# A change to a kernel

A Trainium2 kernel in raw Bass. Each change is traced through the code before it is run; then its result is given, and at the end why.

## The inputs

From the reference program:

~~~python
kernel_name = 'mk_seq_postln_d1_jaxref_r8_3d1109'
~~~

The reference program's inputs, by name, type and shape:

~~~text
L0_attn_x: float32 [4, 256, 256]
L0_attn_w_in: float32 [1280, 256]
L0_attn_w_out: float32 [256, 256]
L0_ffn_gate_w: float32 [64, 256]
L0_ffn_experts_w1: float32 [64, 176, 256]
L0_ffn_experts_w2: float32 [64, 256, 176]
L0_ffn_shared_gate_up: float32 [704, 256]
L0_ffn_shared_down: float32 [256, 352]
~~~

## The kernel

This version passes the check below. Parts that the changes do not touch are left out, as marked.

~~~python
from contextlib import ExitStack
import concourse.bass as bass
from concourse import mybir
P = 128
F32 = mybir.dt.float32
BF16 = mybir.dt.bfloat16
U32 = mybir.dt.uint32
I32 = mybir.dt.int32
ALU = mybir.AluOpType
ACT = mybir.ActivationFunctionType
AX_X = mybir.AxisListType.X
B, S, D = 4, 256, 256
T = B * S
TT = T // P
TB = S // P
DC = D // P
HEADS, HD, CHUNK = 16, 16, 64
E, I, K = 64, 176, 6
# ... lines 19 to 21 left out
UNITS = [(n, 0, T // 2) for n in range(3)] + [(n, 2 * S, 3 * S) for n in range(3)] + [(n, 3 * S, T) for n in range(3)]
RMS_EPS, LN_EPS = 1.1920928955078125e-07, 1e-5
# ... lines 24 to 32 stand in the diff
WP = 12
GROUPS = [1, 1] + [2] * 13 + [1] * 4
IA, IB = P, I - P
ODD = 64
HP = 2 * P + P
G = 4
LAG = 4
C_ID, C_TRI, C_ONE = 0, 128, 256
C_BASE = 384
C_OWN = C_BASE + E
C_IDS = C_OWN + E
C_HS = C_IDS + TT * 8
C_HX = C_HS + DC * LANE
C_TWO, C_EPS, C_RMS = C_HX + 2 * P, C_HX + 2 * P + 1, C_HX + 2 * P + 2
C_END = C_HX + 2 * P + 4
# ... lines 48 to 54 stand in the diff
    with ExitStack() as ctx:
        def sb(name, shape, dt=F32):
            return ctx.enter_context(nc.sbuf_tensor(name, shape, dt))
        def sem(name):
            return ctx.enter_context(nc.semaphore(name))
# ... lines 60 to 65 stand in the diff
        gatew = sb("gatew", [P, DC, E])
        guw = sb("guw", [P, DC, 2 * SI])
        downw = sb("downw", [P, 3, D])
        tri = sb("tri", [P, P], BF16)
        ones = sb("ones", [P, P], BF16)
# ... lines 71 to 74 left out
        av, kk, vv, gg, og = (av0, av1), (kk0, kk1), (vv0, vv1), (gg0, gg1), (og0, og1)
# ... lines 76 to 79 left out
        msq = sb("msq", [P, S])
        rsq = sb("rsq", [P, S])
# ... lines 82 to 85 left out
        x1 = sb("x1", [P, TT, XW])
        base = sb("base", [P, TT, D])
        x1T = sb("x1T", [P, DC, T])
# ... lines 89 to 100 stand in the diff
        w1s = sb("w1s", [P, WP - 4, 2 * DC * I])
        w2s = sb("w2s", [P, WP - 4, 3 * D])
        N1, N2 = 2 * DC * I, 3 * D
# ... lines 104 to 109 left out
        parts = [xtok[:].rearrange("p t d -> p (t d)"), xT[:].rearrange("p b c s -> p (b c s)"),
                 win[:].rearrange("p k c n -> p (k c n)")[:, 0:TD], hsh[:].rearrange("p n t -> p (n t)")[:, 0:TD],
                 shared_mem[:, 3 * U * D:3 * U * D + TD]]
        parts.append(parts[0])
# ... lines 114 to 119 stand in the diff
        fstd = sb("fstd", [P, TT])
        fshift = sb("fshift", [P, TT])
        cnt = sb("cnt", [P, E])
        meta = sb("meta", [1, 1], I32)
        over_w = sb("over_w", [P, TT, E])
        over_z = sb("over_z", [P, TT * K], U32)
        over_f = sb("over_f", [P, TT, K])
# ... lines 127 to 134 stand in the diff
        tri_ready = sem("tri_ready")
        q_ready = sem("q_ready")
        q_squared = sem("q_squared")
        q_copied = sem("q_copied")
        sumsq_ready = sem("sumsq_ready")
        msq_ready = sem("msq_ready")
        rsq_ready = sem("rsq_ready")
        qscale_ready = sem("qscale_ready")
        qn_ready = sem("qn_ready")
        proj_ready = sem("proj_ready")
        evac = sem("evac")
# ... lines 146 to 152 left out
        rstd_ready = sem("rstd_ready")
        x1_ready = sem("x1_ready")
# ... lines 155 to 161 stand in the diff
        rank_ready = sem("rank_ready")
        rank_used = sem("rank_used")
        slot_ready = sem("slot_ready")
# ... lines 165 to 170 left out
        sh_y_used = sem("sh_y_used")
# ... lines 172 to 181 left out
        ymm_ready = sem("ymm_ready")
# ... lines 183 to 185 left out
        over_zidx = sem("over_zidx")
# ... lines 187 to 200 left out
        out_stored = sem("out_stored")
        dstep = sem("dstep")
# ... lines 203 to 219 stand in the diff
            def load_weights(j):
                sp.dma_start(w1r[j % WP], w1[j * P:(j + 1) * P, :]).then_inc(w_ready[j % WP], 16)
                sp.dma_start(w2r[j % WP], w2[j * P:(j + 1) * P, :]).then_inc(w_ready[j % WP], 16)
# ... lines 223 to 226 left out
            for j in range(WP - 2):
                if j == WP - 4:
                    sp.wait_ge(proj_ready, 4 * B)
                load_weights(j)
            sp.wait_ge(scattered, 16 * (TT - TB) * K)
            for j in range(UP):
                if 2 * j < K:
# ... lines 234 to 248 stand in the diff
            with sp.If(over > 0):
                sp.wait_ge(ymm_ready, E // 2)
                with sp.Fori(0, E // 2) as n:
                    sp.dma_start(w1r[0], w1[bass.ds(n * P, P), :]).then_inc(over_loaded, 16)
                    sp.dma_start(w2r[0], w2[bass.ds(n * P, P), :]).then_inc(over_loaded, 16)
                    sp.wait_ge(over_ymm, 2 * TT * n + 2 * TT)
                    sp.sem_inc(sp_turn, 1)
                sp.wait_ge(routed_done, 1)
# ... lines 257 to 277 left out
        def _(pool):
            nc.gpsimd.memset(xg[:], 0.0).then_inc(zero_ready, 1)
            def gates(b):
                i = b % 2
                pool.wait_ge(evac, 5 * b + 3)
                nc.gpsimd.tensor_tensor(kk[i], kk[i], vv[i], ALU.mult).then_inc(kv_ready, 1)
                pool.wait_ge(evac, 5 * b + 5)
                nc.gpsimd.tensor_tensor(og[i], og[i], vv[i], ALU.mult).then_inc(gated_v_ready, 1)
                pool.wait_ge(qn_ready, b + 1)
                nc.gpsimd.tensor_tensor(gg[i], gg[i], qn[b], ALU.mult).then_inc(gated_q_ready, 1)
            def spread(t, k, done):
                n = t * K + k
                nc.gpsimd.indirect_dma_start(rows_dram, bass.IndirectOffsetOnAxis(ap=slot[:, n:n + 1], axis=0),
                                             x1[:, t, :], None, bounds_check=E * P - 1, oob_is_err=False
                                             ).then_inc(done, 16)
            gates(0)
            gates(1)
# ... lines 295 to 305 stand in the diff
            def put_rows(e):
                pool.wait_ge(found_ready, e // G + 1)
# ... lines 308 to 313 left out
            for u in range(U):
                pool.wait_ge(put[u], 16 * (E // U))
# ... lines 316 to 322 stand in the diff
                    nc.gpsimd.indirect_dma_start(part_dram, bass.IndirectOffsetOnAxis(ap=over_z[:, n:n + 1], axis=0),
                                                 ysb[:, 0, :], None, bounds_check=T * K - 1, oob_is_err=False
                                                 ).then_inc(over_step, 16)
                pool.wait_ge(over_step, 16 * TT * K)
                pool.wait_ge(over_added, E * (TT + 1))
            pool.sem_inc(routed_done, 1)
        @block.scalar
        def _(act):
            for b in range(B):
# ... lines 332 to 343 stand in the diff
                act.wait_ge(proj_ready, 4 * b + 1)
                nc.scalar.activation(av[b % 2][:], bank[BA][:], ACT.Sigmoid, bias=cst[:, C_TWO:C_TWO + 1]).then_inc(evac, 1)
            def keep_k(b):
                act.wait_ge(proj_ready, 4 * b + 2)
                nc.scalar.activation(kk[b % 2][:], bank[BK][:], ACT.Tanh).then_inc(evac, 1)
            def keep_v(b):
                act.wait_ge(proj_ready, 4 * b + 3)
                nc.scalar.activation(vv[b % 2][:], bank[BV][:], ACT.Copy).then_inc(evac, 1)
            def keep_g(b):
                act.wait_ge(proj_ready, 4 * b + 4)
                nc.scalar.activation(gg[b % 2][:], bank[BG][:], ACT.Sigmoid).then_inc(evac, 1)
                nc.scalar.activation(og[b % 2][:], bank[BG][:], ACT.Sigmoid, scale=-1.0).then_inc(evac, 1)
            def root(b):
                act.wait_ge(var_ready, b + 1)
                if b > 0:
                    act.wait_ge(x1_ready, b)
                nc.scalar.activation(rstd[:], mv[:, :, 1], ACT.Sqrt, bias=cst[:, C_EPS:C_EPS + 1]).then_inc(rstd_ready, 1)
            def keep_x1t(b):
                act.wait_ge(x1t_ready, b + 1)
                nc.scalar.activation(x1T[:, :, b * S:(b + 1) * S],
# ... lines 364 to 374 stand in the diff
                if n >= 2:
                    act.wait_ge(sh_h_ready, n - 1)
                w = UNITS[n][2] - UNITS[n][1]
# ... lines 378 to 416 stand in the diff
                if j >= UP:
                    act.wait_ge(ymm_ready, j - UP + 1)
                nc.scalar.activation(hT[:, j % UP, 0:HP], bank[2 + j % 2][:, 0:HP], ACT.Silu).then_inc(silu_ready, 1)
            def weigh_y(e):
                act.wait_ge(found_ready, e // G + 1)
                if e >= U:
                    act.wait_ge(put[e % U], 16 * (e // U))
                act.wait_ge(ymm_ready, e // 2 + 1)
                nc.scalar.activation(ysb[:, e % U, :], bank[4 + e % 4][:, 0:D], ACT.Copy,
                                     scale=wts[:, e:e + 1]).then_inc(y_copied, 1)
# ... lines 427 to 442 left out
            def root_f(g):
                act.wait_ge(fvar_ready, g + 1)
                nc.scalar.activation(fstd[:, g * TB:(g + 1) * TB], fmv[:, g * TB:(g + 1) * TB, 1], ACT.Sqrt,
                                     bias=cst[:, C_EPS:C_EPS + 1]).then_inc(fstd_ready, 1)
# ... lines 447 to 457 left out
        def _(pe):
            mm, tp = nc.tensor.matmul, nc.tensor.transpose
            def project(out, kind, b):
                for c2 in range(DC):
                    for c in range(DC):
                        last = mm(out[:, c2 * S:(c2 + 1) * S], win[:, kind, c, c2 * P:(c2 + 1) * P],
                                  xT[:, b, c, :], start=(c == 0), stop=(c == DC - 1))
                return last
            def sum_squares(b):
                pe.wait_ge(q_squared, b + 1)
                for c in range(DC):
                    last = mm(bank[5][b * LANE:(b + 1) * LANE, 0:S],
                              cst[:, C_HS + c * LANE:C_HS + (c + 1) * LANE],
                              sq[b][:, c * S:(c + 1) * S], start=(c == 0), stop=(c == DC - 1))
                last.then_inc(sumsq_ready, 1)
            def spread_scale(b):
                r = slice(b * LANE, (b + 1) * LANE)
                for c in range(DC):
                    last = mm(bank[QOUT[b]][:, c * S:(c + 1) * S], cst[r, C_HX + c * P:C_HX + (c + 1) * P],
                              rsq[r, :], start=True, stop=True)
                last.then_inc(qscale_ready, 1)
            def kind(b, bk, k, done):
                if b == 0:
                    pe.wait_ge(k_loaded[k], 16)
                else:
                    pe.wait_ge(evac, 5 * (b - 1) + done)
                project(bank[bk], k, b).then_inc(proj_ready, 1)
            A_KIND, K_KIND, V_KIND, G_KIND = (BA, KA, 1), (BK, KK, 2), (BV, KV, 3), (BG, KG, 5)
            def attend(b):
# ... lines 487 to 493 stand in the diff
                    for c in range(DC):
                        last = mm(bank[7][:, i * D:(i + 1) * D], yT[:, c * S + i * P:c * S + (i + 1) * P],
                                  wout[:, c, :], start=(c == 0), stop=(c == DC - 1))
                last.then_inc(attn_ready, 1)
            def turn_x1(b):
# ... lines 499 to 504 stand in the diff
                                  x1[:, b * TB + i, c * P:(c + 1) * P], ident)
                last.then_inc(x1t_ready, 1)
            def logits(b):
# ... lines 508 to 516 stand in the diff
                                  gatew[:, c, :], start=(c == 0), stop=(c == DC - 1))
                last.then_inc(logit_ready, 1)
# ... lines 519 to 533 stand in the diff
                m = SM[n]
                if part == 0:
                    if u == 0:
                        pe.wait_ge(loaded[LGU], 16)
                        pe.wait_ge(evac, 5 * (B - 1) + 2)
                    if u == 1:
                        pe.wait_ge(evac, 5 * B)
                    pe.wait_ge(x1t_copied, t1 // S)
                    if u >= 2:
                        pe.wait_ge(sh_h_ready, u - 1)
                col = part * SI + n * P
                for c in range(DC):
                    last = mm(bank[1 + 2 * part + u % 2][0:m, 0:t1 - t0], guw[:, c, col:col + m], x1T[:, c, t0:t1],
                              start=(c == 0), stop=(c == DC - 1))
                last.then_inc(sh_gu_ready, 1)
            def shared_both(u):
                shared_up(u, 0)
                shared_up(u, 1)
            def shared_down(t):
                if t == 0:
                    pe.wait_ge(loaded[LDN], 16)
                    pe.wait_ge(loaded[LDN2], 16)
                    pe.wait_ge(attn_used, B)
                    pe.wait_ge(x1t_copied, B)
                pe.wait_ge(sh_h_ready, 3 if t < 4 else 6 if t < 6 else 9)
                if t >= 2:
                    pe.wait_ge(sh_y_used, t - 1)
                for n, m in enumerate(SM):
# ... lines 562 to 625 stand in the diff
                last = mm(bank[5][:, 0:E], ones[:], mask[:, k, :], start=(k == 0), stop=(k == TT - 1))
            last.then_inc(cnt_ready, 1)
            def turn_x(j):
# ... lines 629 to 631 left out
                for i in range(2):
                    for c in range(DC):
                        last = tp(bank[j % 2][:, i * D + c * P:i * D + (c + 1) * P],
# ... lines 635 to 649 left out
            def up_rest(j):
                for c in range(DC):
                    for i in range(2):
                        w = (i * DC + c) * I
                        last = mm(bank[2 + j % 2][i * ODD:i * ODD + IB, 2 * P:3 * P], w1r[j % WP][:, w + IA:w + I],
# ... lines 655 to 692 left out
            with pe.If(over > 0):
                pe.wait_ge(y_copied, E)
                with pe.Fori(0, E // 2) as n:
                    pe.wait_ge(over_loaded, 32 * n + 32)
                    for i in range(2):
                        r = slice(i * ODD, i * ODD + IB)
                        for t in range(TT):
# ... lines 700 to 702 left out
                            for c in range(DC):
                                last = mm(bank[2][r, 2 * P:3 * P], w1r[0][:, (i * DC + c) * I + IA:(i * DC + c + 1) * I],
# ... lines 705 to 710 left out
                            last = mm(bank[6][:, 0:D], hT[r, 0, 2 * P:3 * P], w2r[0][r, 2 * D:3 * D],
                                      start=False, stop=True)
                            last.then_inc(over_ymm, 1)
        @block.vector
        def _(dve):
            v = nc.vector
            steps = [0]
            def link(ins):
                steps[0] += 1
                ins.then_inc(dstep, 1)
                dve.wait_ge(dstep, steps[0])
            v.memset(fstd[:, 1:2], 1.0).then_inc(warm, 1)
# ... lines 723 to 735 stand in the diff
            def prefix(b):
                a = av[b % 2]
                dve.wait_ge(evac, 5 * b + 1)
                link(v.tensor_scalar(a[:], a[:], 0.6, 0.9995, ALU.max, ALU.min))
                link(v.tensor_tensor_scan(pref, heads[:], a[:], 0.0, ALU.max, ALU.mult))
# ... lines 741 to 747 stand in the diff
                    link(v.tensor_tensor(kk[i], kk[i], vv[i], ALU.mult))
                link(v.scalar_tensor_tensor(wk, pref, PMIN, kk[i], ALU.min, ALU.mult))
# ... lines 750 to 756 stand in the diff
                    dve.wait_ge(evac, 5 * b + 5)
                    link(v.tensor_tensor(gg[i], gg[i], qn[b], ALU.mult))
                    link(v.tensor_tensor(og[i], og[i], vv[i], ALU.mult))
                link(v.scalar_tensor_tensor(wk, st, PMAX, gg[i], ALU.mult, ALU.mult))
                if b > 0:
                    dve.wait_ge(attn_ready, b)
# ... lines 763 to 770 stand in the diff
                for i in range(TB):
                    link(v.bn_stats(bst[:, i, :], res[:, i, :]))
                for i in range(TB):
                    ins = v.bn_aggr(mv[:, i, :], bst[:, i, :])
                ins.then_inc(var_ready, 1)
            def norm(b):
                dve.wait_ge(rstd_ready, b + 1)
                link(v.reciprocal(rstd[:], rstd[:]))
                for i in range(TB):
                    ins = v.tensor_scalar(x1[:, b * TB + i, 0:D], res[:, i, :], mv[:, i, 0:1], rstd[:, i:i + 1],
                                          ALU.subtract, ALU.mult)
                ins.then_inc(x1_ready, 1)
                dve.wait_ge(x1_ready, b + 1)
# ... lines 784 to 819 stand in the diff
                n, t0, t1 = UNITS[u]
                m = SM[n]
                dve.wait_ge(sh_gu_ready, 2 * u + 2)
                dve.wait_ge(sh_silu_ready, u + 1)
                v.tensor_tensor(hsh[0:m, n, t0:t1], sg[u % 2][0:m, 0:t1 - t0],
                                bank[3 + u % 2][0:m, 0:t1 - t0], ALU.mult).then_inc(sh_h_ready, 1)
# ... lines 826 to 870 stand in the diff
                add_shared(t)
            dve.wait_ge(cnt_ready, 1)
            link(v.tensor_scalar(cnt[:], bank[5][:, 0:E], P + 0.5, None, ALU.is_gt))
# ... lines 874 to 876 left out
            def look(g):
                u = g * G % U
                for j in range(G // 2):
                    dve.wait_ge(xg_ready[u // 2 + j], 16 * (g * G // U + 1))
                own = cst[:, C_OWN + g * G:C_OWN + (g + 1) * G]
                link(v.tensor_tensor(same[:], xg[:, u:u + G, XV:XV + 8], own[:, :, None].broadcast_to([P, G, 8]),
                                     ALU.is_equal))
                link(v.tensor_tensor(same[:], same[:], xg[:, u:u + G, XI:XI + 8], ALU.mult))
# ... lines 885 to 891 stand in the diff
                    dve.wait_ge(h_ready, j - UP + 1)
                dve.wait_ge(xt_ready, j + 1)
                v.tensor_copy(xgT[:, j % UP, :], bank[j % 2][:, 0:2 * D]).then_inc(xt_copied, 1)
            for j in range(E // 2):
                keep_x(j)
                if 2 * j % G == 0:
# ... lines 898 to 912 stand in the diff
                        v.tensor_copy(found[:, 0:1], over_w[:, 0, e]).then_inc(over_added, 1)
                        for t in range(TT):
                            dve.wait_ge(over_ymm, 2 * TT * n + i * TT + t + 1)
                            v.scalar_tensor_tensor(base[:, t, :], bank[6][:, 0:D], over_w[:, t, e], base[:, t, :],
                                                   ALU.mult, ALU.add).then_inc(over_added, 1)
            flat = base[:].rearrange("p t d -> p (t d)")
            for k in range(K - 1):
                dve.wait_ge(parts_loaded[k], 16)
                v.tensor_tensor(flat, flat, parts[k], ALU.add).then_inc(parts_used, 1)
                dve.wait_ge(parts_used, k + 1)
            def last_add(g):
# ... lines 924 to 928 left out
                for i in range(TB):
                    ins = v.bn_aggr(fmv[:, g * TB + i, :], bst[:, i, :])
# ... lines 931 to 944 left out
            v.tensor_scalar(base[:, t, :], base[:, t, :], fmv[:, t, 0:1], fstd[:, t:t + 1],
                            ALU.subtract, ALU.mult).then_inc(fin_last, 1)
def constants():
    import numpy as np
    c = np.zeros((P, C_END), np.float32)
    p = np.arange(P)
    c[:, C_ID:C_ID + P] = np.eye(P)
    c[:, C_TRI:C_TRI + P] = p[:, None] < p[None, :]
    c[:, C_ONE:C_ONE + P] = 1.0
    c[:, C_BASE:C_BASE + E] = TOP - P * np.arange(E)
    c[:, C_OWN:C_OWN + E] = TOP - P * np.arange(E) - p[:, None]
    ids = np.zeros((P, TT, 8))
    ids[:, :, 0:K] = np.arange(K) * T + p[:, None, None] * TT + np.arange(TT)[None, :, None] - MISS
    c[:, C_IDS:C_IDS + TT * 8] = ids.reshape(P, TT * 8)
    c[:, C_TWO] = 2.0
# ... lines 960 to 1000 left out
~~~

## The check

Each version is built for the chip and then run in the instruction-level simulator with its race detector on. The run must end, and the outputs must be finite and agree with the reference within bounds. A version can fail by a data race, a semaphore race, a deadlock, NaN or inf, wrong values, a read of memory that it has not written, or a refusal by the build. The simulator fills memory that was never written with NaN and refuses most reads of bytes that still belong to an earlier tile.

## Change 1, to the kernel above

~~~diff
--- before.py
+++ after.py
@@ -24,9 +24,10 @@
 W = DC * S
 LANE = 2 * HEADS
 PMIN, PMAX = 1e-6, 1e6
-XC, XV, XI, XW = D, D + E, D + E + 8, D + E + 16
+XC, XV, XI, XS, XW = D, D + E, D + E + 8, D + E + 14, D + E + 16
 TOP = 2 * E * P
 MISS = 8192.0
+CHOSEN = 1024.0
 BIG = 3.0e38
 U = 8
 UP = U // 2
@@ -48,7 +49,7 @@
 KQ, KK, KV, KA, KG = 0, 1, 2, 3, 4
 BK, BV, BA, BG = 1, 2, 3, 4
 QIN = (0, 6, 7, 4)
-QOUT = (0, 6, 7, 0)
+QOUT = (0, 0, 6, 4)
 def build(nc, x_tok, x_t, w_in, w_out, gate, w1, w2, gu, down, const, out):
     rows_dram = nc.dram_tensor("slot_rows", [E * P, XW], F32).ap()
     part_dram = nc.dram_tensor("part_rows", [T * K, D], F32).ap()
@@ -60,6 +61,7 @@
         bank = [ctx.enter_context(nc.psum_tensor(f"bank{i}", [P, 512], F32)) for i in range(8)]
         cst = sb("cst", [P, C_END])
         xtok = sb("xtok", [P, TT, D])
+        drop = sb("drop", [P, P], BF16)
         xT = sb("xT", [P, B, DC, S])
         win = sb("win", [P, 5, DC, D])
         wout = sb("wout", [P, DC, D])
@@ -89,12 +91,10 @@
         top = sb("top", [P, TB, 8])
         ntop = sb("ntop", [P, TB])
         left = sb("left", [P, TB, E])
-        lg = sb("lg", [P, TB, E])
         mask = sb("mask", [P, TT, E], BF16)
-        ex = sb("ex", [P, TB, E])
-        den = sb("den", [P, TB])
-        fits = sb("fits", [P, TT, E])
-        place_v = sb("place_v", [P, TB, E])
+        ex = sb("ex", [P, TB, K])
+        place_v = sb("place_v", [P, TT, E])
+        gap = sb("gap", [P, TB, E])
         slot = sb("slot", [P, TT * K], U32)
         sg = [sb(f"sg{i}", [P, 512]) for i in range(2)]
         hsh = sb("hsh", [P, 3, T])
@@ -114,6 +114,8 @@
         xg = sb("xg", [P, U, XW])
         same = sb("same", [P, G, 8])
         found = sb("found", [P, G])
+        share = sb("share", [P, G])
+        over_s = sb("over_s", [P, TT])
         wts = sb("wts", [P, E])
         rid = sb("rid", [P, E], U32)
         fmv = sb("fmv", [P, TT, 2])
@@ -127,8 +129,8 @@
         ident = cst[:, C_ID:C_ID + P]
         x_loaded = [sem(f"x_loaded{b}") for b in range(B)]
         k_loaded = [sem(f"k_loaded{i}") for i in range(5)]
-        loaded = [sem(f"loaded{i}") for i in range(7)]
-        LX, LWOUT, LGATE, LGU, LDN, LCST, LDN2 = range(7)
+        loaded = [sem(f"loaded{i}") for i in range(8)]
+        LX, LWOUT, LGATE, LGU, LDN, LCST, LDN2, LX0 = range(8)
         warm = sem("warm")
         zero_ready = sem("zero_ready")
         rows_zeroed = sem("rows_zeroed")
@@ -155,7 +157,6 @@
         x1t_ready = sem("x1t_ready")
         x1t_copied = sem("x1t_copied")
         logit_ready = sem("logit_ready")
-        logit_copied = sem("logit_copied")
         ntop_ready = sem("ntop_ready")
         exp_ready = sem("exp_ready")
         mask_ready = sem("mask_ready")
@@ -203,17 +204,19 @@
         block = ctx.enter_context(nc.Block())
         @block.sync
         def _(sp):
-            for kind in (KQ, KA, KK, KV, KG):
+            for kind in (KA, KK, KQ, KV, KG):
                 sp.dma_start(win[:, kind], w_in[kind].rearrange("p (c n) -> p c n", c=DC)).then_inc(k_loaded[kind], 16)
-                if kind == KQ:
+                if kind == KK:
                     sp.dma_start(cst[:], const).then_inc(loaded[LCST], 16)
+            tokens = x_tok.rearrange("(t p) d -> p t d", p=P)
             sp.dma_start(wout[:], w_out.rearrange("(c p) n -> p c n", p=P)).then_inc(loaded[LWOUT], 16)
-            sp.dma_start(xtok[:], x_tok.rearrange("(t p) d -> p t d", p=P)).then_inc(loaded[LX], 16)
+            sp.dma_start(xtok[:, 0:TB], tokens[:, 0:TB]).then_inc(loaded[LX0], 16)
             sp.dma_start(gatew[:], gate.rearrange("(c p) n -> p c n", p=P)).then_inc(loaded[LGATE], 16)
             sp.wait_ge(zero_ready, 1)
             sp.dma_start(rows_dram.rearrange("(p n u) w -> p n (u w)", p=P, u=U),
                          xg[:].rearrange("p u w -> p (u w)")[:, None, :].broadcast_to([P, E // U, U * XW])
                          ).then_inc(rows_zeroed, 16)
+            sp.dma_start(xtok[:, TB:TT], tokens[:, TB:TT]).then_inc(loaded[LX], 16)
             sp.dma_start(guw[:], gu.rearrange("(c p) n -> p c n", p=P)).then_inc(loaded[LGU], 16)
             sp.dma_start(downw[:, 0:2, :], down[0:2 * P].rearrange("(c p) n -> p c n", p=P)).then_inc(loaded[LDN], 16)
             sp.dma_start(downw[0:SM[2], 2, :], down[2 * P:SI]).then_inc(loaded[LDN2], 16)
@@ -234,15 +237,15 @@
                     for k in range(2 * j, 2 * j + 2):
                         sp.wait_ge(last_scattered[k], 16 * TB)
                 load_rows(j)
-            sp.wait_ge(sh_y_used, TT)
-            for j in range(WP - 2, WP):
-                load_weights(j)
             for j in range(UP, E // 2):
                 sp.wait_ge(xt_ready, j - UP + 1)
                 sp.wait_ge(found_ready, (2 * (j - UP) + 1) // G + 1)
                 load_rows(j)
-                if WP <= j + 2 < E // 2:
-                    sp.wait_ge(ymm_ready, j + 2 - WP + 1)
+                if WP - 2 <= j + 2 < E // 2:
+                    if j + 2 < WP:
+                        sp.wait_ge(sh_y_used, TT)
+                    else:
+                        sp.wait_ge(ymm_ready, j + 2 - WP + 1)
                     load_weights(j + 2)
             sp.wait_ge(meta_ready, 1)
             over = sp.value_load(meta[0:1, 0:1], min_val=0, max_val=1)
@@ -295,11 +298,11 @@
             pool.wait_ge(rows_zeroed, 16)
             for t in range(TT - TB):
                 pool.wait_ge(slot_ready, t // TB + 1)
+                pool.wait_ge(exp_ready, t // TB + 1)
                 for k in range(K):
                     spread(t, k, scattered)
-                if t == 0:
-                    gates(2)
             pool.wait_ge(slot_ready, B)
+            pool.wait_ge(exp_ready, B)
             for k in range(K):
                 for t in range(TT - TB, TT):
                     spread(t, k, last_scattered[k])
@@ -316,7 +319,7 @@
             pool.wait_ge(meta_ready, 1)
             over = pool.value_load(meta[0:1, 0:1], min_val=0, max_val=1)
             with pool.If(over > 0):
-                pool.wait_ge(over_zidx, 5)
+                pool.wait_ge(over_zidx, 7)
                 nc.gpsimd.memset(ysb[:, 0, :], 0.0).then_inc(over_zero, 1)
                 pool.wait_ge(over_zero, 1)
                 for n in range(TT * K):
@@ -332,12 +335,13 @@
                 act.dma_start(xT[:, b], x_t[b].rearrange("p (c t) -> p c t", c=DC)).then_inc(x_loaded[b], 16)
             act.wait_ge(warm, 1)
             nc.scalar.activation(fstd[:, 0:1], fstd[:, 1:2], ACT.Sqrt)
-            for b in range(B):
+            def square_q(b):
                 act.wait_ge(q_copied, b + 1)
                 nc.scalar.activation(sq[b], qn[b], ACT.Square).then_inc(q_squared, 1)
-            act.wait_ge(loaded[LCST], 16)
-            act.wait_ge(sumsq_ready, B)
-            nc.scalar.activation(msq[:], bank[5][:, 0:S], ACT.Sqrt, bias=cst[:, C_RMS:C_RMS + 1]).then_inc(msq_ready, 1)
+            def root_q(r, n):
+                act.wait_ge(loaded[LCST], 16)
+                act.wait_ge(sumsq_ready, n)
+                nc.scalar.activation(msq[r, :], bank[5][r, 0:S], ACT.Sqrt, bias=cst[r, C_RMS:C_RMS + 1]).then_inc(msq_ready, 1)
             def keep_a(b):
                 if b >= 2:
                     act.wait_ge(y_ready, b - 1)
@@ -364,11 +368,12 @@
                                      bank[6][:].rearrange("p (c t) -> p c t", c=DC), ACT.Copy).then_inc(x1t_copied, 1)
             def power(b):
                 act.wait_ge(ntop_ready, b + 1)
-                if b > 0:
-                    act.wait_ge(slot_ready, b)
-                for i in range(TB):
-                    nc.scalar.activation(ex[:, i, :], lg[:, i, :], ACT.Exp,
-                                         bias=ntop[:, i:i + 1]).then_inc(exp_ready, 1)
+                for i in range(TB):
+                    t = b * TB + i
+                    nc.scalar.activation(x1[:, t, XC:XC + E], bank[5][:, i * E:(i + 1) * E], ACT.Exp, bias=ntop[:, i:i + 1])
+                    ins = nc.scalar.activation(ex[:, i, :], top[:, i, 0:K], ACT.Exp, bias=ntop[:, i:i + 1],
+                                               accum_out=x1[:, t, XS:XS + 1])
+                ins.then_inc(exp_ready, 1)
             def shared_gate(n):
                 m = SM[n % 3]
                 act.wait_ge(sh_gu_ready, 2 * n + 1)
@@ -378,39 +383,32 @@
                 nc.scalar.activation(sg[n % 2][0:m, 0:w], bank[1 + n % 2][0:m, 0:w], ACT.Silu).then_inc(sh_silu_ready, 1)
             keep_a(0)
             keep_k(0)
+            square_q(0)
             keep_v(0)
             keep_g(0)
+            root_q(slice(0, LANE), 1)
+            for b in range(1, B):
+                square_q(b)
+            root_q(slice(0, P), B)
+            root(0)
             keep_a(1)
             keep_k(1)
-            root(0)
+            keep_x1t(0)
             keep_v(1)
             keep_g(1)
-            keep_x1t(0)
             power(0)
-            keep_a(2)
-            keep_k(2)
-            keep_v(2)
-            keep_g(2)
-            keep_a(3)
-            root(1)
-            keep_k(3)
-            keep_v(3)
-            keep_x1t(1)
-            power(1)
-            keep_g(3)
-            shared_gate(0)
-            root(2)
-            shared_gate(1)
-            keep_x1t(2)
-            power(2)
-            shared_gate(2)
-            shared_gate(3)
-            shared_gate(4)
-            root(3)
-            shared_gate(5)
-            keep_x1t(3)
-            power(3)
-            for n in range(6, 9):
+            for b in (1, 2):
+                keep_a(b + 1)
+                root(b)
+                keep_k(b + 1)
+                keep_x1t(b)
+                keep_v(b + 1)
+                keep_g(b + 1)
+                power(b)
+            root(B - 1)
+            keep_x1t(B - 1)
+            power(B - 1)
+            for n in range(9):
                 shared_gate(n)
             def silu(j):
                 act.wait_ge(h_ready, j + 1)
@@ -487,7 +485,7 @@
                 pe.wait_ge(y_ready, b + 1)
                 if b == 0:
                     pe.wait_ge(loaded[LWOUT], 16)
-                    pe.wait_ge(qn_ready, 3)
+                    pe.wait_ge(q_copied, 3)
                 else:
                     pe.wait_ge(attn_used, b)
                 for i in range(TB):
@@ -499,6 +497,8 @@
                 pe.wait_ge(x1_ready, b + 1)
                 if b > 0:
                     pe.wait_ge(x1t_copied, b)
+                else:
+                    pe.wait_ge(qn_ready, 3)
                 for i in range(TB):
                     for c in range(DC):
                         last = tp(bank[6][:, c * S + i * P:c * S + (i + 1) * P],
@@ -508,9 +508,9 @@
                 pe.wait_ge(x1t_copied, b + 1)
                 if b == 0:
                     pe.wait_ge(loaded[LGATE], 16)
-                    pe.wait_ge(msq_ready, 1)
+                    pe.wait_ge(msq_ready, 2)
                 else:
-                    pe.wait_ge(logit_copied, b)
+                    pe.wait_ge(exp_ready, b)
                 for i in range(TB):
                     for c in range(DC):
                         last = mm(bank[5][:, i * E:(i + 1) * E], x1T[:, c, b * S + i * P:b * S + (i + 1) * P],
@@ -519,15 +519,17 @@
             def ranks(b):
                 pe.wait_ge(mask_ready, b + 1)
                 if b == 0:
-                    pe.wait_ge(tri_ready, 2)
+                    pe.wait_ge(tri_ready, 3)
+                    pe.wait_ge(qn_ready, 2)
                 else:
                     pe.wait_ge(rank_used, b)
                 for i in range(TB):
                     tile = b * TB + i
                     o = bank[0][:, i * E:(i + 1) * E]
-                    last = mm(o, tri[:], mask[:, tile, :], start=True, stop=(tile == 0))
+                    mm(o, tri[:], mask[:, tile, :], start=True, stop=False)
                     for k in range(tile):
-                        last = mm(o, ones[:], mask[:, k, :], start=False, stop=(k == tile - 1))
+                        mm(o, ones[:], mask[:, k, :], start=False, stop=False)
+                    last = mm(o, drop[:], mask[:, tile, :], start=False, stop=True)
                 last.then_inc(rank_ready, 1)
             def shared_up(u, part):
                 n, t0, t1 = UNITS[u]
@@ -562,64 +564,61 @@
                     last = mm(bank[6 + t % 2][:, 0:D], hsh[0:m, n, t * P:(t + 1) * P], downw[0:m, n, :],
                               start=(n == 0), stop=(n == 2))
                 last.then_inc(sh_y_ready, 1)
-            pe.wait_ge(k_loaded[KQ], 16)
-            for b in range(B):
+            def queries(b):
+                if b == 0:
+                    pe.wait_ge(k_loaded[KQ], 16)
                 pe.wait_ge(x_loaded[b], 16)
+                if b == B - 1:
+                    pe.wait_ge(evac, 5)
                 project(bank[QIN[b]], KQ, b).then_inc(q_ready, 1)
+            pe.wait_ge(x_loaded[0], 16)
+            kind(0, *A_KIND)
+            kind(0, *K_KIND)
+            queries(0)
+            kind(0, *V_KIND)
+            kind(0, *G_KIND)
             pe.wait_ge(loaded[LCST], 16)
-            for b in range(B - 1):
+            sum_squares(0)
+            queries(1)
+            pe.wait_ge(rsq_ready, 1)
+            pe.wait_ge(q_copied, 1)
+            spread_scale(0)
+            queries(2)
+            queries(3)
+            for b in range(1, B):
                 sum_squares(b)
-            kind(0, *A_KIND)
-            sum_squares(B - 1)
-            kind(0, *K_KIND)
-            kind(0, *V_KIND)
+            attend(0)
+            pe.wait_ge(rsq_ready, 2)
+            pe.wait_ge(qn_ready, 1)
             pe.wait_ge(q_copied, B)
-            kind(0, *G_KIND)
-            pe.wait_ge(rsq_ready, 1)
-            for b in range(B - 1):
+            for b in range(1, B):
                 spread_scale(b)
             kind(1, *A_KIND)
             kind(1, *K_KIND)
-            pe.wait_ge(qn_ready, 1)
-            spread_scale(B - 1)
-            attend(0)
+            turn_x1(0)
             kind(1, *V_KIND)
+            logits(0)
+            pe.wait_ge(qn_ready, B)
             kind(1, *G_KIND)
-            turn_x1(0)
-            logits(0)
-            kind(2, *A_KIND)
             ranks(0)
-            kind(2, *K_KIND)
-            kind(2, *V_KIND)
-            kind(2, *G_KIND)
-            kind(3, *A_KIND)
-            attend(1)
-            kind(3, *K_KIND)
-            kind(3, *V_KIND)
-            turn_x1(1)
-            logits(1)
-            kind(3, *G_KIND)
-            ranks(1)
+            for b in (1, 2):
+                kind(b + 1, *A_KIND)
+                attend(b)
+                kind(b + 1, *K_KIND)
+                turn_x1(b)
+                kind(b + 1, *V_KIND)
+                logits(b)
+                kind(b + 1, *G_KIND)
+                ranks(b)
             shared_both(0)
-            attend(2)
+            attend(B - 1)
             shared_both(1)
-            turn_x1(2)
-            logits(2)
-            shared_up(2, 0)
-            ranks(2)
-            shared_up(2, 1)
-            shared_both(3)
-            attend(3)
-            shared_both(4)
-            shared_both(5)
-            turn_x1(3)
-            logits(3)
-            shared_down(0)
-            shared_down(1)
-            ranks(3)
-            for u in range(6, 9):
+            turn_x1(B - 1)
+            logits(B - 1)
+            ranks(B - 1)
+            for u in range(2, 9):
                 shared_both(u)
-            for t in range(2, TT):
+            for t in range(TT):
                 shared_down(t)
             pe.wait_ge(rank_used, B)
             for k in range(TT):
@@ -723,13 +722,14 @@
             link(v.memset(heads[:], 0.0))
             link(v.memset(heads[:].rearrange("p (n s) -> p n s", s=CHUNK)[:, :, 0], 1.0))
             link(v.memset(top[:, :, 6:8], BIG))
-            for b in range(B):
+            def copy_q(b):
                 dve.wait_ge(q_ready, b + 1)
                 v.tensor_copy(qn[b], bank[QIN[b]][:]).then_inc(q_copied, 1)
-            dve.wait_ge(loaded[LCST], 16)
-            v.tensor_copy(tri[:], cst[:, C_TRI:C_TRI + P]).then_inc(tri_ready, 1)
-            v.tensor_copy(ones[:], cst[:, C_ONE:C_ONE + P]).then_inc(tri_ready, 1)
-            link(v.tensor_copy(x1[:, :, XI:XI + 8], cst[:, C_IDS:C_IDS + TT * 8].rearrange("p (t k) -> p t k", k=8)))
+            def flip_q(r, n):
+                dve.wait_ge(msq_ready, n)
+                if n > 1:
+                    dve.wait_ge(qscale_ready, 1)
+                v.reciprocal(rsq[r, :], msq[r, :]).then_inc(rsq_ready, 1)
             def scale_q(b):
                 dve.wait_ge(qscale_ready, b + 1)
                 v.tensor_tensor(qn[b], qn[b], bank[QOUT[b]][:], ALU.mult).then_inc(qn_ready, 1)
@@ -741,7 +741,7 @@
                 link(v.memset(a[:, S:S + 1], 0.0))
             def recur(b):
                 i = b % 2
-                if b < B - 1:
+                if b < 2:
                     dve.wait_ge(kv_ready, b + 1)
                 else:
                     dve.wait_ge(evac, 5 * b + 3)
@@ -750,7 +750,7 @@
                 link(v.tensor_tensor_scan(st, av[i][:], wk, 0.0, ALU.mult, ALU.add))
             def gate_state(b):
                 i = b % 2
-                if b < B - 1:
+                if b < 2:
                     dve.wait_ge(gated_q_ready, b + 1)
                     dve.wait_ge(gated_v_ready, b + 1)
                 else:
@@ -763,8 +763,8 @@
                 v.tensor_tensor(yT, wk, og[i], ALU.add).then_inc(y_ready, 1)
             def moments(b):
                 dve.wait_ge(attn_ready, b + 1)
-                if b == 0:
-                    dve.wait_ge(loaded[LX], 16)
+                if b < 2:
+                    dve.wait_ge(loaded[(LX0, LX)[b]], 16)
                 v.tensor_tensor(res[:], bank[7][:].rearrange("p (t d) -> p t d", t=TB),
                                 xtok[:, b * TB:(b + 1) * TB, :], ALU.add).then_inc(attn_used, 1)
                 dve.wait_ge(attn_used, b + 1)
@@ -784,36 +784,25 @@
             def choose(b):
                 dve.wait_ge(logit_ready, b + 1)
                 if b > 0:
-                    dve.wait_ge(exp_ready, TB * b)
-                v.tensor_copy(lg[:], bank[5][:, 0:TB * E].rearrange("p (t e) -> p t e", t=TB)).then_inc(logit_copied, 1)
-                dve.wait_ge(logit_copied, b + 1)
+                    dve.wait_ge(exp_ready, b)
+                lg = bank[5][:, 0:TB * E].rearrange("p (t e) -> p t e", t=TB)
                 for i in range(TB):
                     link(v.max(left[:, i, 0:8], lg[:, i, :]))
-                v.tensor_scalar(ntop[:], left[:, :, 0], -1.0, None, ALU.mult).then_inc(ntop_ready, 1)
                 link(v.tensor_copy(top[:, :, 0:6], left[:, :, 0:6]))
                 for i in range(TB):
                     link(v.match_replace(left[:, i, :], top[:, i, :], lg[:, i, :], -BIG))
                 v.tensor_scalar(mask[:, b * TB:(b + 1) * TB, :], left[:], -0.5 * BIG, None, ALU.is_lt).then_inc(mask_ready, 1)
-                dve.wait_ge(mask_ready, b + 1)
+                v.tensor_scalar(ntop[:], top[:, :, 0], -1.0, None, ALU.mult).then_inc(ntop_ready, 1)
             def place(b):
                 t0, t1 = b * TB, (b + 1) * TB
-                m = mask[:, t0:t1, :]
-                dve.wait_ge(exp_ready, TB * (b + 1))
-                for i in range(TB):
-                    link(v.scalar_tensor_tensor(ex[:, i, :], ex[:, i, :], 1.0, mask[:, t0 + i, :], ALU.mult, ALU.mult,
-                                                accum_out=den[:, i:i + 1]))
-                link(v.reciprocal(den[:], den[:]))
-                for i in range(TB):
-                    link(v.tensor_scalar(x1[:, t0 + i, XC:XC + E], ex[:, i, :], den[:, i:i + 1], None, ALU.mult))
                 dve.wait_ge(rank_ready, b + 1)
                 rank = bank[0][:, 0:TB * E].rearrange("p (t e) -> p t e", t=TB)
-                link(v.scalar_tensor_tensor(fits[:, t0:t1, :], rank, P - 0.5, m, ALU.is_lt, ALU.mult))
-                v.tensor_tensor(place_v[:], cst[:, None, C_BASE:C_BASE + E].broadcast_to([P, TB, E]), rank,
-                                ALU.subtract).then_inc(rank_used, 1)
+                link(v.tensor_tensor(gap[:], cst[:, None, C_BASE:C_BASE + E].broadcast_to([P, TB, E]), rank, ALU.subtract))
+                v.scalar_tensor_tensor(place_v[:, t0:t1, :], rank, P - 0.5 - CHOSEN, gap[:], ALU.is_lt,
+                                       ALU.mult).then_inc(rank_used, 1)
                 dve.wait_ge(rank_used, b + 1)
-                link(v.tensor_tensor(place_v[:], place_v[:], fits[:, t0:t1, :], ALU.mult))
-                for i in range(TB):
-                    link(v.max(x1[:, t0 + i, XV:XV + 8], place_v[:, i, :]))
+                for i in range(TB):
+                    link(v.max(x1[:, t0 + i, XV:XV + 8], place_v[:, t0 + i, :]))
                 v.tensor_scalar(slot[:, t0 * K:t1 * K].rearrange("p (t k) -> p t k", k=K), x1[:, t0:t1, XV:XV + K],
                                 -1.0, float(TOP), ALU.mult, ALU.add).then_inc(slot_ready, 1)
             def shared_h(u):
@@ -826,45 +815,44 @@
             def add_shared(t):
                 dve.wait_ge(sh_y_ready, t + 1)
                 v.tensor_tensor(base[:, t, :], x1[:, t, 0:D], bank[6 + t % 2][:, 0:D], ALU.add).then_inc(sh_y_used, 1)
-            dve.wait_ge(msq_ready, 1)
-            v.reciprocal(rsq[:], msq[:]).then_inc(rsq_ready, 1)
             prefix(0)
+            copy_q(0)
+            dve.wait_ge(loaded[LCST], 16)
+            v.tensor_copy(tri[:], cst[:, C_TRI:C_TRI + P]).then_inc(tri_ready, 1)
+            v.tensor_copy(ones[:], cst[:, C_ONE:C_ONE + P]).then_inc(tri_ready, 1)
+            v.tensor_scalar(drop[:], ident, -CHOSEN, None, ALU.mult).then_inc(tri_ready, 1)
+            link(v.tensor_copy(x1[:, :, XI:XI + 8], cst[:, C_IDS:C_IDS + TT * 8].rearrange("p (t k) -> p t k", k=8)))
             recur(0)
-            for b in range(B - 1):
+            flip_q(slice(0, LANE), 1)
+            copy_q(1)
+            scale_q(0)
+            copy_q(2)
+            gate_state(0)
+            copy_q(3)
+            flip_q(slice(0, P), 2)
+            moments(0)
+            for b in range(1, B):
                 scale_q(b)
-            gate_state(0)
-            scale_q(B - 1)
+            norm(0)
             prefix(1)
-            moments(0)
-            norm(0)
             choose(0)
+            recur(1)
             place(0)
-            recur(1)
-            gate_state(1)
-            prefix(2)
-            moments(1)
-            norm(1)
-            recur(2)
-            choose(1)
-            place(1)
-            gate_state(2)
-            shared_h(0)
-            prefix(3)
-            moments(2)
-            shared_h(1)
-            norm(2)
-            recur(3)
-            choose(2)
-            place(2)
-            gate_state(3)
-            shared_h(2)
-            shared_h(3)
-            moments(3)
-            shared_h(4)
-            norm(3)
-            shared_h(5)
-            choose(3)
-            place(3)
+            for b in (1, 2):
+                gate_state(b)
+                prefix(b + 1)
+                moments(b)
+                norm(b)
+                recur(b + 1)
+                choose(b)
+                place(b)
+            gate_state(B - 1)
+            moments(B - 1)
+            norm(B - 1)
+            choose(B - 1)
+            place(B - 1)
+            for u in range(6):
+                shared_h(u)
             for u in range(6, 9):
                 shared_h(u)
             for t in range(TT):
@@ -885,7 +873,11 @@
                 link(v.tensor_reduce(found[:], same[:], AX_X, ALU.add))
                 for j in range(G):
                     e = g * G + j
-                    v.tensor_copy(wts[:, e:e + 1], xg[:, u + j, XC + e:XC + e + 1])
+                    ins = v.tensor_copy(wts[:, e:e + 1], xg[:, u + j, XC + e:XC + e + 1])
+                link(ins)
+                link(v.tensor_scalar(share[:], xg[:, u:u + G, XS], 1.0, None, ALU.max))
+                link(v.reciprocal(share[:], share[:]))
+                link(v.tensor_tensor(wts[:, g * G:(g + 1) * G], wts[:, g * G:(g + 1) * G], share[:], ALU.mult))
                 v.tensor_scalar(rid[:, g * G:(g + 1) * G], found[:], MISS, None, ALU.add).then_inc(found_ready, 1)
             def keep_x(j):
                 if j >= UP:
@@ -898,15 +890,17 @@
                     look(2 * j // G)
             over_n = dve.value_load(meta[0:1, 0:1], min_val=0, max_val=1)
             with dve.If(over_n > 0):
-                v.tensor_scalar(over_w[:], fits[:], -1.0, 1.0, ALU.mult, ALU.add).then_inc(over_zidx, 1)
+                v.reciprocal(over_s[:], x1[:, :, XS]).then_inc(over_zidx, 1)
+                v.scalar_tensor_tensor(over_w[:], place_v[:], 0.5, mask[:], ALU.is_lt, ALU.mult).then_inc(over_zidx, 1)
                 v.tensor_scalar(over_f[:], x1[:, :, XV:XV + K], 0.5, -MISS, ALU.is_lt, ALU.mult).then_inc(over_zidx, 1)
-                dve.wait_ge(over_zidx, 2)
+                dve.wait_ge(over_zidx, 3)
                 v.tensor_tensor(over_w[:], over_w[:], x1[:, :, XC:XC + E], ALU.mult).then_inc(over_zidx, 1)
                 v.tensor_tensor(over_f[:], over_f[:], x1[:, :, XI:XI + K], ALU.add).then_inc(over_zidx, 1)
-                dve.wait_ge(over_zidx, 4)
+                dve.wait_ge(over_zidx, 5)
+                v.tensor_tensor(over_w[:], over_w[:], over_s[:, :, None].broadcast_to([P, TT, E]), ALU.mult).then_inc(over_zidx, 1)
                 v.tensor_scalar(over_z[:].rearrange("p (t k) -> p t k", k=K), over_f[:], 2 * MISS, None,
                                 ALU.add).then_inc(over_zidx, 1)
-                dve.wait_ge(over_zidx, 5)
+                dve.wait_ge(over_zidx, 7)
                 with dve.Fori(0, E // 2) as n:
                     for i in range(2):
                         e = bass.ds(n * 2 + i, 1)
~~~

### Trace

1. The diff, in order:
 - Adds `XS = D+E+14` = 334 and `CHOSEN = 1024.0`.
 - `QOUT` becomes (0, 0, 6, 4).
 - Adds `drop` (BF16). Removes `lg`, `den` and `fits`. Resizes `ex` and `place_v`. Adds `gap`, `share`, `over_s` and semaphore LX0; removes `logit_copied`.
 - SP: load order changes, `xtok` is split, and the late weight loads move into the row loop.
 - Pool: waits on `exp_ready`, `gates(2)` is removed, and the `over_zidx` count becomes 7.
 - ACT: adds `square_q` and `root_q`; `power` writes raw exponentials to x1 and the sum of the exponentials of `top`'s first K to XS; new order.
 - PE: new waits, a `drop` matmul in `ranks`, new order.
 - DVE: q helpers; `choose` reads bank 5; `place` is rewritten; `look` divides by the sum; the overflow path changes; new order.

2. Q banks. QIN is (0, 6, 7, 4).
 - `queries(3)` writes bank 4 after `evac` 5, once both reads of G(0) are done.
 - `spread_scale(0)` writes bank 0 after `q_copied` 1. `spread_scale(1)` reuses it after `qn_ready` 1.
 - Batch 2 writes bank 6 and batch 3 writes bank 4, both after `q_copied` 4.
 - `turn_x1(0)` takes bank 6 after `qn_ready` 3, `ranks(0)` takes bank 0 after 2, and `kind(1, G)` takes bank 4 after 4.
 - `attend(0)` takes bank 7 after `q_copied` 3. Each reuse has its wait.

3. msq and rsq. Does the second `root_q` overwrite `msq[0:32]` under DVE's first reciprocal? It waits for `sumsq_ready` 4, and PE issues sums 1 to 3 after `rsq_ready` 1. The second `flip_q` waits `qscale_ready` 1, so the read of `rsq[0:32]` is over. While ACT reads bank 5 partitions 0-31, the next sums write partitions 32-127. The Trainium skill's PSUM page says different quadrants of one bank may be accessed together. No conflict here.

4. Could the start of the schedule lock up?
 - PE: A, K, q0, V, G, sum 0 (`q_squared` 1). ACT reaches `square_q(0)` after `keep_k(0)`; DVE reaches `copy_q(0)` after `prefix(0)`.
 - `recur(0)` needs Pool after `evac` 3. `flip_q` needs `sumsq_ready` 1. `scale_q(0)` needs `spread_scale(0)`. Pool's gg multiply then meets `qn_ready` 1, and `gate_state(0)` proceeds.
 - `copy_q(3)` precedes sums 1 to 3, and `attend(0)` follows.
 - Middle trip b=1: `keep_a(2)`, `root(1)`, `keep_k(2)`, `keep_x1t(1)`, V, G, `power(1)` match PE's A, attend, K, turn, V, logits, G, ranks. DVE's `recur(2)` takes the direct `evac` 13 path, matching the removed `gates(2)`.
 - Last: `place(3)` precedes `shared_h(0)`, and `ranks(3)` precedes `shared_both(2)`. Every wait has a producer.

5. Bank 5. `choose` links its max and match_replace reads before `ntop_ready`, and ACT reads after that. `logits(b)` waits `exp_ready` b. The count matmul waits only `rank_used`, but PE first passes `shared_down`, which needs `sh_h_ready` 9. That needs ACT's shared gates, issued behind `power(3)` in its FIFO queue. `top` and `ntop` are rewritten only after `exp_ready` b, and the count's bank is free.

6. XS lies in XI:XI+8 at lane 6. DVE fills that range early and linked; `power` writes XS later. In `look`, lane 6 is multiplied by an equality against `own`, whose least value is 16384 - 8064 - 127 = 8193. The seventh value of `place_v` is 0, so the lane contributes 0. `share` is clamped at 1 for zero rows, so the reciprocal stays finite.

7. SP's weight loads: `load_weights(10)` and `(11)` now come at j=8 and 9, after `sh_y_used` 16 tile increments (TT is 8, so the wait is 8). From j=10 the `ymm_ready` wait recycles slots as before. PE reaches the shared downs without those slots, so this closes. `xtok` tiles 2-7 are covered by LX at b=1.

8. Values in `ranks` and `place`. `drop` is -1024 on the diagonal, so `mm(o, drop[:], mask[:, tile, :])` adds -1024 at a chosen entry. Bank 0 holds r - 1024 for a chosen pair with earlier count r, and r otherwise. The test `rank < P - 0.5 - CHOSEN` is r < 127.5 for chosen entries and false for unchosen ones.
 Is the 1024 removed before the place is used? `gap` is `C_BASE - rank` = 16384 - 128e - (r - 1024) = 17408 - 128e - r. `place_v` takes that value and `slot` is `-1*XV + TOP` = 128e + r - 1024. The constants still give `C_BASE = TOP - P*e` and `C_OWN = TOP - P*e - p`. No printed line puts the 1024 back.

9. By hand:
 - e=20, r=5: slot 1541, which is expert 12, row 5. Its XV is 14843, and `own` for expert 12, row 5 is 16384 - 1536 - 5 = 14843. So `look` accepts it as a row of expert 12, multiplies by x1's column 12, and the wrong expert runs it.
 - e=63, r=0: slot 7040, expert 55. Experts 56-63 receive none.
 - e=3, r=0: XV is 17024, above every `own` (maximum 16384), and slot is -640 into a U32. Wrapped, it fails `bounds_check=E*P - 1` and is dropped. Clamped to 0, it lands in row 0, where 17024 never equals 16384.

10. What follows for `part_dram`? For e below 8 no row matches, `found` is 0, and `rid` is 8192, beyond T*K = 6144. So nobody puts the part row of that (token, k) pair. The zero-filling path runs only under `over > 0` and selects XV < 0.5, whereas 17024 is not below 0.5. `rows_dram` is zeroed at the start, but no printed line fills `part_dram`. The parts are then loaded and added: `v.tensor_tensor(flat, flat, parts[k], ALU.add)`. Unwritten DRAM holds NaN in the simulator, so every token that picked an expert below 8 has NaN in that part row.

11. Weighing. Banks, semaphores and order hold in the printed lines. The unremoved 1024 is certain on every schedule. Tokens of experts 8-63 would be finite but wrong; tokens of experts 0-7 read part rows that were never put, which should show as NaN. If `part_dram` were filled in unseen lines, the result would be wrong values instead. The forecast is NaN, with wrong values or a reported unwritten read as the nearest alternatives.

Verdict before the run: it produces NaN or inf (chance of passing: 4 in 100).

### Result

The version failed with a data race.

~~~text
RaceCondition: Single-core race (core 0)
READ(cst) without proper synchronization with prior op WRITE(cst) that updates loaded5 to 16, but this READ only waited on loaded5 >= 0. The prior op is SDMA packets on HWDGE queue of SP (qSPDynamicHW) engines 0,1,2,3,4,5,6,7,8,9,10,11,12,13,14,15 (#2 on engine 0).
Prior Instruction I-54 :  SP DMACopy out=[dt.float32@cst_set:[[900, 128], [1, 900]]] in=[dt.float32@const_set:[[900, 128], [1, 900]]] queue=qSPDynamicHW mode=Copy oob_is_err=True cce_op=AluOpType.bypass single_packet=False ant_dge_precooked=True  update:S[loaded5]+=16
Current Instruction I-1003 : ACT Activation wait:S[proj_ready]>=1 out=[dt.float32@shared_mem_set:[[9216, 128], [1, 512]]] in=[dt.float32@bank3_set:[[512, 128], [1, 512]], dt.float32@cst_set+896:[[900, 128], [1, 1]], 1, 0] func=ActivationFunctionType.Sigmoid  update:S[evac]++1
~~~

## Trying a fix

The current instruction, I-1003, is the Sigmoid of `keep_a(0)`: it waits for `proj_ready` 1 and reads `cst` at column 896, `C_TWO`, as bias. The prior one, I-54, is SP's load of `cst`, which raises `loaded5`, that is `loaded[LCST]`, to 16. Before the change ACT waited for it ahead of `keep_a(0)`; now that wait sits in `root_q`, first called after `keep_g(0)`. PE's A projection waits only for its own loads. ACT therefore needs the wait ahead of `keep_a(0)`, its first reader of `cst`; PE and DVE already have theirs. A second fault stands in steps 8 to 10: `gap` is 1024 too high. Lowering `C_BASE` by `CHOSEN` cancels the drop before `place_v`, so XV, `slot` and `C_OWN` agree again.

~~~diff
--- before.py
+++ after.py
@@ -382,4 +382,5 @@
                 w = UNITS[n][2] - UNITS[n][1]
                 nc.scalar.activation(sg[n % 2][0:m, 0:w], bank[1 + n % 2][0:m, 0:w], ACT.Silu).then_inc(sh_silu_ready, 1)
+            act.wait_ge(loaded[LCST], 16)
             keep_a(0)
             keep_k(0)
@@ -946,5 +947,5 @@
     c[:, C_TRI:C_TRI + P] = p[:, None] < p[None, :]
     c[:, C_ONE:C_ONE + P] = 1.0
-    c[:, C_BASE:C_BASE + E] = TOP - P * np.arange(E)
+    c[:, C_BASE:C_BASE + E] = TOP - CHOSEN - P * np.arange(E)
     c[:, C_OWN:C_OWN + E] = TOP - P * np.arange(E) - p[:, None]
     ids = np.zeros((P, TT, 8))
~~~

The load of `cst` waits for nothing on ACT, so the added wait cannot lock up, and it orders every later ACT read. With `C_BASE` lowered, a chosen entry gives 16384 - 128e - r and slot 128e + r; unchosen ones stay 0, and all values are exact in fp32. The remaining risk is the reordered start: `sq`, `pref`, `wk` and `st` have their addresses in left-out lines, and an unordered overlap there would show as another race. Chance of passing: 72 in 100.

The patched version passed the check.

The pass confirms that the two lines together are enough; the patched version was not run on a chip, and neither line was tested alone. The try's "`gap` is 1024 too high" holds for chosen entries only; the others are multiplied by 0. Its "a chosen entry gives 16384 - 128e - r" holds only for r below 128; a chosen entry with a larger r gets 0 from the test. Given up: the first sigmoid can no longer run before the constants have landed. The wait in `root_q` is now redundant.

## Why change 1 failed

The deciding rule is the checker's, and the Trainium skill's page "DMA: Bandwidth & Descriptors" agrees: only the full 16 means that the data has landed. Before the change PE also waited for LCST ahead of `kind(0, *A_KIND)`; now that wait follows G. A chip could therefore use a stale bias, depending on timing (not run). For the offset the rule is arithmetic: whatever `drop` adds must be taken back before the place is used.

The trace in hindsight. Step 4 fell short. It listed "PE: A, K, q0, V, G, sum 0" only to look for a lock-up, and closed with "Every wait has a producer". It never asked which waits `keep_a(0)` had lost. Its "`copy_q(3)` precedes sums 1 to 3" is also too broad: `sum_squares(b)` waits for `q_squared` b + 1, so only sum 3 must follow `copy_q(3)`. The search for a lock-up does not depend on it. Step 1 recorded `root_q` as an addition, although the hunk also removes the wait that stood before `keep_a(0)`. Step 11's "semaphores and order hold" rested on that gap. Listing the readers of `cst` against the new order on ACT and PE would have shown it.

Step 7's "16 tile increments" is wrong: the wait is for 8, as its own bracket says. Step 3 describes an overlap that cannot occur: PE issues sums 1 to 3 after `rsq_ready` 1, which follows ACT's first read of bank 5, and the second `root_q` waits for `sumsq_ready` 4. Its verdict of no conflict stands on those waits, without the quadrant rule.

Steps 8 and 9 found a second fault by arithmetic, and the patched version mends it. Its symptom was not run, since the race ended the failing run first. Step 10's NaN was not shown; part of `put_rows` and perhaps other `part_dram` code are left out.

To carry over. When a change moves a load-completion wait or reorders work around it, list every reader of the loaded buffer, bias operands included. For each, find a wait for the load's full count that still comes before it, on its own engine or through a chain of semaphores from another engine.
